# A change to a kernel

A Trainium2 kernel in raw Bass. Each change is traced through the code before it is run; then its result is given, and at the end why.

## The inputs

From the reference program:

~~~python
kernel_name = 'mk_xattn_ffn_d1_seqx_r2_b52df1'
~~~

The reference program's inputs, by name, type and shape:

~~~text
x: float32 [2, 1024, 2048]
pos_BxS: int32 [2, 1024]
ctx_1024: float32 [2, 2048, 512]
L0_xattn_attn_read_w: float32 [512, 3, 4]
L0_xattn_attn_read_g: float32 [1536]
L0_xattn_attn_read_b: float32 [1536]
L0_xattn_qkv_w: float32 [3, 512, 512]
L0_xattn_attn_wod_w: float32 [520, 512]
L0_xattn_attn_wab_w: float32 [112, 512]
L0_xattn_attn_wab_b: float32 [112]
L0_xattn_attn_du_w: float32 [512, 8]
L0_xattn_attn_du_b: float32 [512]
L0_xattn_mlp_read_w: float32 [512, 2, 4]
L0_xattn_mlp_read_g: float32 [1024]
L0_xattn_mlp_read_b: float32 [1024]
L0_xattn_mlp_wod_w: float32 [520, 2048]
L0_xattn_mlp_wab_w: float32 [112, 2048]
L0_xattn_mlp_wab_b: float32 [112]
L0_xattn_mlp_du_w: float32 [512, 8]
L0_xattn_mlp_du_b: float32 [512]
L0_ffn_A: float32 [8, 16, 2048]
L0_ffn_B: float32 [8, 2048, 16]
L0_ffn_Wr: float32 [8, 2048]
L0_ffn_br: float32 [8]
~~~

## The kernel

This version passes the check below. Parts that the changes do not touch are left out, as marked.

~~~python
from contextlib import ExitStack
import numpy as np
import concourse.bass as bass
from concourse import mybir
F32 = mybir.dt.float32
F32R = mybir.dt.float32r
BF16 = mybir.dt.bfloat16
I32 = mybir.dt.int32
ALU = mybir.AluOpType
ACT = mybir.ActivationFunctionType
AX_X = mybir.AxisListType.X
P = 128
B, L, D = 2, 1024, 2048
H, C = 512, 4
NH = 16
HD = H // NH
HALF = HD // 2
RH = 16
HS = H // RH
DR = 8
M = 2048
NE, RANK = 8, 16
EPS = 1e-5
SSM_EPS = 1e-5
T = B * L
NT = T // P
TPB = L // P
BLK = 512
TB = BLK // P
NBLK = T // BLK
DCH = D // P
HCH = H // P
MCH = M // P
NA = (C - 1) * RH
GATES = 2 * NA + RH
ABW = DR + GATES
WOD = H + ABW
RD1, RD2 = 3, 2
HPC = P // C
EW = NE * RANK
# ... lines 41 to 43 left out
class Engine:
    def __init__(self, e):
        self.e, self.met = e, {}
    def wait_ge(self, sem, value):
        if value > self.met.get(sem.name, 0):
            self.met[sem.name] = value
            self.e.wait_ge(sem, value)
class Steps:
    def __init__(self, sem):
        self.sem, self.n = sem, 0
    def then_inc(self, instruction):
        self.n += 1
        instruction.then_inc(self.sem, 1)
        return self.n
class Ring:
# ... lines 59 to 70 stand in the diff
        return self.sems[self.table[key][0]]
# ... lines 72 to 78 stand in the diff
            expA, expB, br, out):
    with ExitStack() as ctx:
        def sem(name):
            return ctx.enter_context(nc.semaphore(name))
        def sems(name, n):
            return [sem(f"{name}{k}") for k in range(n)]
        ps = ctx.enter_context(nc.psum_tensor("ps", [P, 8, 512], F32))
# ... lines 86 to 89 left out
        oT_d = dram("attention_out", [NT, P, HCH, P])
        win_d = dram("mlp_in_split", [2 * MCH, P, 2, HCH * P])
        hs_d = dram("hidden_after_attention", [NT, P, D])
        x2_d = dram("x_after_layer", [NT, P, D])
# ... lines 94 to 107 left out
        V, S, G = nc.vector, nc.scalar, nc.gpsimd
        pe, act, dve, pool, sp = (Engine(e) for e in (nc.tensor, nc.scalar, nc.vector, nc.gpsimd, nc.sync))
        dve_own, act_own, pool_own = (Steps(sem(n)) for n in ("dve_own", "act_own", "pool_own"))
        ident = sb("ident", [P, P])
        mhalf = sb("mhalf", [P, 4])
        rstd1 = sb("rstd1", [P, NT])
        nmr1 = sb("nmr1", [P, NT])
        keep = place[0]
        negm1 = sb("p_negmean", [P, NT])
# ... lines 117 to 183 left out
        low = [sb("e_low0", [P, EW + NE])]
# ... lines 185 to 195 left out
        hs = [sb(f"m_hs{k}", [P, D]) for k in range(3)]
        m_x = [sb("m_x", [P, D])]
        Ab = [sb(f"m_A{k}", [P, NA * HS]) for k in range(2)]
        outs2 = [sb(f"m_mlp_out{k}", [P, H]) for k in range(TB)]
        ab2 = [sb(f"m_mlp_ab{k}", [P, ABW]) for k in range(TB)]
        delta = [sb(f"m_delta{k}", [P, H]) for k in range(2)]
        tmp = [sb(f"m_tmp{k}", [P, H]) for k in range(2)]
        g1 = [sb(f"m_gate{k}", [P, 4, NA]) for k in range(2)]
# ... lines 204 to 207 left out
        tT = [sb(f"m_turned{k}", [P, BLK]) for k in range(2)]
# ... lines 209 to 218 left out
        yhi = sb("m_yhi", [P, RD2 * HCH, BLK], F32R)
        ylo = sb("m_ylo", [P, RD2 * HCH, BLK], F32R)
# ... lines 221 to 224 left out
        for k, start, end in ((2, yhi_place, hT_place), (3, hT_place, attend_end)):
# ... lines 226 to 228 left out
            else:
                hs.append(sb("m_first_hs", [P, D]))
            Ab.append(sb(f"m_first_A{k}", [P, NA * HS]))
            delta.append(sb(f"m_first_delta{k}", [P, H]))
            tmp.append(sb(f"m_first_tmp{k}", [P, H]))
            g1.append(sb(f"m_first_gate{k}", [P, 4, NA]))
# ... lines 235 to 237 left out
        hs += [sb(f"m_last_hs{k}", [P, D]) for k in range(2)]
        assert place[0] <= y2_end
        place[0] = yhi_place
        m_x.append(sb("m_last_x", [P, D]))
# ... lines 242 to 262 left out
        inv_ready, wide_ready, wide_turned, o_ready = (
            sem(n) for n in ("inv_ready", "wide_ready", "wide_turned", "o_ready"))
        oT_stored = sems("oT_stored", 2)
        raw_loaded, two_stored, two_ready = sems("raw_loaded", 2), sems("two_stored", 2), sem("two_ready")
        const2_loaded, rep2_loaded = (sem(n) for n in ("const2_loaded", "rep2_loaded"))
# ... lines 268 to 277 stand in the diff
            sem(n) for n in ("y2_ready", "turn2_mm", "yhi_ready", "ylo_ready"))
        wt_loaded = sems("wt_loaded", NW)
        mlp_mm, wod2_mm = sem("mlp_mm"), sem("wod2_mm")
        eA_loaded, eB_loaded = sem("eA_loaded"), sem("eB_loaded")
# ... lines 282 to 290 left out
        def project_pe():
# ... lines 292 to 298 left out
            def read(i):
# ... lines 300 to 351 left out
        def project_dve():
            n48 = DCH * RD1
            dve.wait_ge(rep1_loaded, 32)
            V.tensor_tensor(read1[:, :, :, :].rearrange("p a b c -> p (a b) c"),
                            wrep1[:, :].unsqueeze(2).broadcast_to([P, n48, HPC]),
                            p_spread[:, :].unsqueeze(1).broadcast_to([P, n48, HPC]), ALU.mult).then_inc(tables_ready, 1)
# ... lines 358 to 364 left out
            def read_a(i):
# ... lines 366 to 375 left out
                dve_own.then_inc(V.tensor_scalar(negm1[:, i:i + 1], p_mv[:, s, 0:1], -1.0, None, ALU.mult))
                V.tensor_scalar(p_mv[:, s, 2:3], p_mv[:, s, 1:2], EPS, None, ALU.add).then_inc(var1_ready, 1)
            def read_b(i):
# ... lines 379 to 383 left out
                V.scalar_tensor_tensor(
# ... lines 385 to 387 left out
                    op0=ALU.mult, op1=ALU.add).then_inc(z_ready, 1)
# ... lines 389 to 395 left out
                n = dve_own.then_inc(V.tensor_tensor(p_mv[:, s, 3:4], rstd1[:, i:i + 1], rstd1[:, i:i + 1], ALU.mult))
                dve_own.then_inc(V.tensor_tensor(nmr1[:, i:i + 1], rstd1[:, i:i + 1], negm1[:, i:i + 1], ALU.mult))
                dve.wait_ge(dve_own.sem, n)
                V.tensor_scalar(p_sc[:, s, 0, :], p_my[:, s, :, 1], p_mv[:, s, 3:4], EPS,
                                ALU.mult, ALU.add).then_inc(yvar1_ready, 1)
# ... lines 401 to 470 left out
        def project_act():
# ... lines 472 to 481 left out
            def turn(blk):
                act.wait_ge(scale1_loaded, 32)
                for k in range(0, RD1 * HCH, 2):
# ... lines 485 to 487 left out
                    S.activation(yT[:, k, :], ps[:, b, :], ACT.Identity, bias=bet1[:, k:k + 1],
                                 scale=gam1[:, k:k + 1]).then_inc(emptied[b], 1)
# ... lines 490 to 548 left out
        def project_sp():
# ... lines 550 to 552 left out
            def load(i):
# ... lines 554 to 786 left out
        def attend_act():
# ... lines 788 to 799 left out
            def turn(n):
                si, u, qt, heads = units[n]
                kept, q = kept_of(si), qt - sets[si][1]
                for p, part in enumerate(parts_of(n)):
# ... lines 804 to 809 left out
                    S.activation(kept[:, heads[j0]:heads[j1] + 1, k0:k1 + 1, P * q:P * q + P],
                                 ps[:, b, 0:P * len(part)].rearrange("p (a k b) -> p a k b", a=j1 + 1 - j0, b=P),
                                 ACT.Copy).then_inc(emptied[b], 1)
            def turn_sums(si):
# ... lines 814 to 816 left out
                S.activation(rT[:, 0:w], ps[:, b, 0:w], ACT.Copy).then_inc(emptied[b], 1)
# ... lines 818 to 826 left out
        def attend_pool():
            for n in range(NU):
                if n % 4 == 0 and n // 4 < 2 * MCH:
# ... lines 830 to 833 left out
                    m = pool_own.then_inc(G.tensor_scalar(w_two[s][:, 0, :], w_raw[s][:, :], 1.0, None, ALU.mult))
# ... lines 835 to 839 left out
        def load_head(n):
# ... lines 841 to 844 left out
            if n >= NS:
                sp.wait_ge(scores_mm, last_unit_of_head(n - NS) + 1)
# ... lines 847 to 850 left out
        def load_v(f4):
            b, h4 = divmod(f4, NH // 4)
            s = f4 % VR
            if f4 >= VR:
                sp.wait_ge(values_mm, 3 * (f4 - VR) + 3)
            move(a_v[s][:, :, :], v_d[b, :, :, P * h4:P * h4 + P]).then_inc(v_loaded[s], 16)
        def load_first_heads():
            sp.wait_ge(turn1_mm, 12 * NBLK)
            for s in range(2):
                sp.wait_ge(split_stored[s], 64 * 2 * (L // BLK))
                sp.wait_ge(v_stored[s], 16)
# ... lines 862 to 866 left out
        def attend_sp():
            for s in range(2):
                sp.wait_ge(split_stored[s], 64 * 2 * NBLK)
                sp.wait_ge(v_stored[s], 16 * (NBLK // 2))
            sp.wait_ge(v_mm, 4 * NBLK)
            def load_raw(u):
                if u < 2 * MCH:
                    sp.wait_ge(two_ready, u - 1)
                    move(w_raw[u % 2][:, :], mlp_inT[u]).then_inc(raw_loaded[u % 2], 16)
            def store_two(u):
                sp.wait_ge(two_ready, u + 1)
                move(win_d[u], w_two[u % 2][:, :, :]).then_inc(two_stored[u % 2], 16)
            def store_o(si):
                f4, q0, qn = sets[si]
                b, h4 = divmod(f4, NH // 4)
                sp.wait_ge(o_ready, si + 1)
                for q in range(qn):
                    move(oT_d[b * TPB + q0 + q, :, h4, :], a_oT[si % 2][:, P * q:P * q + P]).then_inc(oT_stored[si % 2], 16)
# ... lines 885 to 908 left out
        def prepare_sp():
# ... lines 910 to 913 left out
            for k, (wab, duw, dub) in enumerate(((wab1_b, du1T, du1_b), (wab2_b, du2T, du2_b))):
                sp.wait_ge(memsets_done, ZEROS + 4 * k + 1)
                move(duT[k][0:DR, :], duw).then_inc(const2_loaded, 16)
                move(duT[k][32:33, :], dub.unsqueeze(0)).then_inc(const2_loaded, 16)
                move(gates_b[k][:, DR:ABW], wab.unsqueeze(0).broadcast_to([P, GATES])).then_inc(const2_loaded, 16)
        def prepare_pool():
            for k in range(2):
                G.memset(duT[k][:, :], 0.0).then_inc(memsets_done, 1)
                G.memset(dlT[k][:, :], 0.0).then_inc(memsets_done, 1)
                pool.wait_ge(memsets_done, ZEROS + 4 * k + 2)
                G.memset(dlT[k][32:33, :], 1.0).then_inc(memsets_done, 1)
                pool.wait_ge(memsets_done, ZEROS + 4 * k + 3)
                G.memset(gates_b[k][:, 0:DR], 0.0).then_inc(memsets_done, 1)
        def prepare_dve():
            n32 = DCH * RD2
            dve.wait_ge(rep2_loaded, 32)
            V.tensor_tensor(read2[:, :, :, :].rearrange("p a b c -> p (a b) c"),
# ... lines 931 to 957 stand in the diff
            else:
                placed += [(A_BASE[i] + at, ("a", i, part, q)) for part, q, at in A_AT]
            placed += [(W_BASE[i] + at, ("w", i, part, q)) for part, q, at in W_AT]
            placed += [(E_BASE[i] + at, ("e", i, part, q)) for part, q, at in E_AT]
        order = [entry for at, entry in sorted(placed, key=lambda p: p[0])]
        lane_of, hs_of, lane_before, hs_before, number, hs_loads, quarter = {}, {}, {}, {}, {}, {}, {}
        on_lane, in_hs, made = {}, {}, {}
        stores = dict.fromkeys(range(6), 0)
        for what, i, part, q in order:
            if what in "aw":
                if part == "load":
                    if what == "a":
                        lane, h = (i, i) if i < TB else (0, 0)
                    elif i < NT - TB:
                        lane, h = 1, 1 + i % 2
# ... lines 973 to 982 stand in the diff
                assert q is not None or made[part, what] == i + 1
            if part == "turn" and what in "ae":
                quarter[what, i, q] = len(quarter)
        stored = {}
        for kind in "aw":
            count = {}
            for i in range(NT):
                h = hs_of[kind, i]
                count[h] = count.get(h, 0) + 16
                stored[kind, i] = count[h]
        def nth(part, what, i):
            return number[part, what, i]
        def nth_before(part, what, i):
            return number[(part, *lane_before[what, i])] if lane_before[what, i] else 0
        one = Ring([6, 7, 0, 1], emptied, {**dict.fromkeys(range(4), 0), 4: turned.count[4], 5: turned.count[5],
                                           6: PROJECT_EMPTIED, 7: turned.count[7]})
        for what, i, part, q in order:
            first = what == "a" and i < TB
            pair = 2 if first and i % 2 else 4
# ... lines 1002 to 1019 stand in the diff
                one.plan((what, i, "out", q))
            if what in "ts":
                one.plan((what, i, q))
            if what == "m" and part < 32:
                one.plan((what, i, part), part % 4)
            if what == "m" and part >= 32 and (part - 32) % MCH == 0:
                for b in range(4):
                    one.plan(("d", i, (part - 32) // MCH, b), b)
            if what == "m" and (i, part) == (NBLK - 1, 63):
                one.banks = [6, 7, 0, 1, 2, 3]
# ... lines 1030 to 1032 left out
        def wod2_count(blk, q2, k, e=1):
            return 17 * (2 * blk + q2) + k + 1 + (1 if k == MCH - 1 and e == 1 else 0)
        weights = []
        for what, i, part, q in order:
            if what == "a" and part == "wod":
# ... lines 1038 to 1040 left out
        weight_at = {key: n for n, key in enumerate(weights)}
        def used_weights(n):
            what, i, k = weights[n]
            if what == "w1":
                sp.wait_ge(write_mm, HCH * i + k + 1)
            elif k < 32:
                sp.wait_ge(mlp_mm, 32 * i + k + 1)
            else:
                sp.wait_ge(wod2_mm, wod2_count(i, (k - 32) // MCH, (k - 32) % MCH))
        def load_weights(n):
# ... lines 1051 to 1058 left out
            elif k < 32:
                g2, mc = UNITS[k]
                u = 2 * mc + g2
                sp.wait_ge(two_stored[u % 2], 16 * (u // 2 + 1))
# ... lines 1063 to 1073 left out
        def bank_of(*key):
            return ps[:, one.bank(key), :]
        def wait_for_bank(e, *key):
            e.wait_ge(one.sem(key), one.before(key))
        def wait_for_emptied(e, *key):
            e.wait_ge(one.sem(key), one.emptied(key))
        def turn_quarter(what, i, q):
            h = hs[hs_of["a" if what == "a" else "w", i]]
            pe.wait_ge(one.sem((what, i, "turn", q)), one.before((what, i, "turn", q)))
            for j in range(4):
                m = nc.tensor.transpose(bank_of(what, i, "turn", q)[:, P * j:P * j + P],
                                        h[:, P * (4 * q + j):P * (4 * q + j) + P], ident[:, :])
            m.then_inc(turnq_mm, 1)
        def write_pe(what, i, part, q):
# ... lines 1088 to 1090 left out
            if part == "wod" and what == "a":
                pe.wait_ge(oT_loaded[k], 16 if i < TB else 16 * (i - TB + 2))
                wait_for_bank(pe, what, i, "out")
                wait_for_bank(pe, what, i, "ab")
                for kc in range(HCH):
# ... lines 1096 to 1099 left out
                    m.then_inc(write_mm, 1)
            if part == "low":
                if what == "a":
                    wait_for_emptied(pe, what, i, "ab")
                else:
                    wait_for_emptied(pe, "d", i // TB, i % TB // 2, 2 * (i % 2) + 1)
                wait_for_bank(pe, what, i, "low")
                nc.tensor.transpose(ps[0:DR, one.bank((what, i, "low")), 0:P], ab_t[:, 0:DR],
                                    ident[:, :]).then_inc(low_mm, 1)
            if part == "delta":
                wait_for_emptied(pe, what, i, "low")
                pe.wait_ge(const2_loaded, 128)
                wait_for_bank(pe, what, i, "delta")
                nc.tensor.matmul(bank_of(what, i, "delta"), dlT[k][:, :], duT[w][:, :],
                                 start=True, stop=True).then_inc(delta_mm, 1)
            if part == "turn" and what == "a":
                pe.wait_ge(hs_ready, nth("sum", what, i))
                turn_quarter(what, i, q)
            if part == "read":
                pe.wait_ge(tables_ready, READ2)
                wait_for_emptied(pe, what, i, "turn", q)
                if q % 2 == 0:
                    wait_for_bank(pe, what, i, "read", q // 2)
# ... lines 1123 to 1125 left out
                    m = nc.tensor.matmul(bank_of(what, i, "read", q // 2)[:, q2 * (jj % 8):q2 * (jj % 8) + q2],
                                         tT[quarter[what, i, q] % 2][:, P * j:P * j + P],
                                         read2[:, jj, :, :].rearrange("p b c -> p (b c)"), start=True, stop=True)
                m.then_inc(quarter_used, 1)
        def expert_pe(i, part, q):
            if part == "turn":
                pe.wait_ge(x2_ready, i + 1)
                turn_quarter("e", i, q)
            if part == "down":
                pe.wait_ge(eA_loaded, 16)
                wait_for_emptied(pe, "e", i, "turn", q)
                if q == 0:
                    wait_for_bank(pe, "e", i, "down")
# ... lines 1139 to 1142 left out
                m.then_inc(quarter_used, 1)
            if part == "lowT":
                pe.wait_ge(elw_ready, i + 1)
                wait_for_bank(pe, "e", i, "lowT")
                nc.tensor.transpose(bank_of("e", i, "lowT")[:, 0:P], lw[i % 2][:, :], ident[:, :]).then_inc(elwT_mm, 1)
            if part == "out":
                pe.wait_ge(eB_loaded, 32)
                wait_for_emptied(pe, "e", i, "lowT")
# ... lines 1151 to 1161 left out
        def turn_pe(blk, k):
# ... lines 1163 to 1165 left out
            for q in range(TB):
                m = nc.tensor.transpose(bank_of("t", blk, k)[:, P * q:P * q + P],
                                        y2[q][:, o, P * hc:P * hc + P], ident[:, :])
            m.then_inc(turn2_mm, 1)
        def mlp_pe(blk, step):
            s = weights_needed("m", blk, step)
            if step < 32:
                g2, mc = UNITS[step]
                wait_for_bank(pe, "m", blk, step)
                for ic in range(HCH):
                    k = g2 * HCH + ic
                    pe.wait_ge(ylo_ready, 8 * blk + k + 1)
                    for p3, (wl, y) in enumerate(((0, yhi), (0, ylo), (1, yhi))):
                        m = nc.tensor.matmul(bank_of("m", blk, step), win[s][:, wl, ic, :], y[:, k, :],
# ... lines 1180 to 1194 left out
        def mix_pe():
            pe.wait_ge(exp_ready, NU)
            for b in (4, 5, 7):
                pe.wait_ge(emptied[b], turned.count[b])
            pe.wait_ge(o_ready, NSETS)
            for what, i, part, q in order:
                if what in "aw":
                    write_pe(what, i, part, q)
                elif what == "e":
                    expert_pe(i, part, q)
                elif what == "s":
                    sums_pe()
                elif what == "t":
# ... lines 1208 to 1219 stand in the diff
            out_t, ab_t = out_of(what, i)
            g, al = g1[k], ab_t[:, DR:DR + NA]
            A2 = Ab[k][:, :].rearrange("p (s n) -> p s n", s=HS)
            Ah = Ab[k][:, :].rearrange("p (h c) -> p h c", c=C - 1)
            h4 = hs[h][:, :].rearrange("p (h c) -> p h c", c=C)
            if part == "wod":
                dve.wait_ge(write_mm, HCH * (i + 1))
                dve.wait_ge(const2_loaded, 128)
                dve.wait_ge(memsets_done, CONSTS_SET)
                dve.wait_ge(low_mm, nth_before("low", what, i))
                V.tensor_tensor(ab_t[:, :], bank_of(what, i, "ab")[:, 0:ABW], gates_b[0][:, :],
                                ALU.add).then_inc(one.sem((what, i, "ab")), 1)
            if part == "low":
                dve.wait_ge(low_mm, nth("low", what, i))
                dve.wait_ge(delta_mm, nth_before("delta", what, i))
# ... lines 1235 to 1249 stand in the diff
                dve.wait_ge(dve_own.sem, n)
                n = dve_own.then_inc(V.tensor_tensor(g[:, 2, :], g[:, 3, :], ab_t[:, DR + NA:DR + 2 * NA], ALU.mult))
                dve.wait_ge(dve_own.sem, n)
            if part == "scale":
                bs = ab_t[:, DR + 2 * NA:ABW].unsqueeze(1).broadcast_to([P, HS, RH])
# ... lines 1255 to 1258 left out
                n = dve_own.then_inc(V.tensor_tensor(
                    tmp[k][:, :].rearrange("p (s r) -> p s r", s=HS),
                    delta[k][:, :].rearrange("p (s r) -> p s r", s=HS), bs, ALU.mult))
                dve.wait_ge(dve_own.sem, n)
                n = dve_own.then_inc(V.tensor_tensor(tmp[k][:, :], tmp[k][:, :], out_t[:, :], ALU.mult))
                dve.wait_ge(dve_own.sem, n)
                if what == "a":
                    dve.wait_ge(hs_scaled, i + 1)
                else:
# ... lines 1268 to 1274 stand in the diff
                dve.wait_ge(dve_own.sem, n)
                n = dve_own.then_inc(V.tensor_tensor(
                    Ah, Ah, out_t[:, :].unsqueeze(2).broadcast_to([P, H, C - 1]), ALU.mult))
# ... lines 1278 to 1285 stand in the diff
                    yv = bank_of(what, i, "read", a).rearrange("p (j o h) -> p j o h", o=RD2, h=HPC)
                    dve.wait_ge(quarter_used, quarter[what, i, 2 * a + 1] + 1)
                    for o in range(RD2):
                        n = dve_own.then_inc(V.bn_stats(m_st[:, c, o, a, :], yv[:, :, o, :]))
                dve.wait_ge(dve_own.sem, n)
                dve.wait_ge(y2_ready, i - TB + 1)
                for o in range(RD2):
                    n = dve_own.then_inc(V.bn_aggr(m_my[:, c, o, :], m_st[:, c, o, :, :]))
                dve.wait_ge(dve_own.sem, n)
                V.tensor_scalar(m_sc[:, c, 0, :], m_my[:, c, :, 1], EPS, None, ALU.add).then_inc(yvar2_ready, 1)
            if part == "norm":
                c = i % TB
                dve.wait_ge(yrstd2_ready, i + 1)
                V.scalar_tensor_tensor(out=m_sc[:, c, 2, :], in0=m_my[:, c, :, 0], scalar=-1.0, in1=m_sc[:, c, 1, :],
                                       op0=ALU.mult, op1=ALU.mult).then_inc(yscale2_ready, 1)
        def expert_dve(i, part, q):
            X, m, s = hs[hs_of["w", i]], e_mv[i % 4], i % 2
            r = e_rt[s]
            if part == "stats":
                dve.wait_ge(x2_ready, i + 1)
                for a in range(4):
                    c = dve_own.then_inc(V.bn_stats(e_st[s][:, a, :], X[:, 512 * a:512 * a + 512]))
                dve.wait_ge(dve_own.sem, c)
                c = dve_own.then_inc(V.bn_aggr(m[:, 0:2], e_st[s][:, :, :]))
# ... lines 1310 to 1317 stand in the diff
                wait_for_emptied(dve, "s", 0, None)
                V.scalar_tensor_tensor(out=low[s][:, :], in0=asum[:, :], scalar=m[:, 2:3],
                                       in1=bank_of("e", i, "down")[:, 0:EW + NE], op0=ALU.mult,
                                       op1=ALU.add).then_inc(one.sem(("e", i, "down")), 1)
                wait_for_emptied(dve, "e", i, "down")
                dve.wait_ge(erstd_ready, i + 1)
                dve.wait_ge(eB_loaded, 32)
                c = dve_own.then_inc(V.scalar_tensor_tensor(
                    out=r[:, 0, :], in0=low[s][:, EW:EW + NE], scalar=m[:, 4:5], in1=brb[:, :],
# ... lines 1327 to 1333 stand in the diff
                c = dve_own.then_inc(V.tensor_scalar(r[:, 2, :], r[:, 1, :], m[:, 7:8], SCALE, ALU.mult, ALU.mult))
                dve.wait_ge(dve_own.sem, c)
                dve.wait_ge(elwT_mm, i - 1)
                V.scalar_tensor_tensor(
                    out=lw[s][:, :].rearrange("p (e r) -> p e r", e=NE),
                    in0=low[s][:, 0:EW].rearrange("p (e r) -> p e r", e=NE), scalar=m[:, 4:5],
                    in1=r[:, 2, :].unsqueeze(2).broadcast_to([P, NE, RANK]),
                    op0=ALU.mult, op1=ALU.mult).then_inc(elw_ready, 1)
            if part == "out":
                dve.wait_ge(eout_mm, 4 * i + q + 1)
                V.tensor_tensor(X[:, 512 * q:512 * q + 512], bank_of("e", i, "out", q), X[:, 512 * q:512 * q + 512],
                                ALU.add).then_inc(one.sem(("e", i, "out", q)), 1)
        def sums_dve():
            dve.wait_ge(sums_mm, 4)
            V.tensor_copy(asum[:, :], bank_of("s", 0, None)[:, 0:EW + NE]).then_inc(one.sem(("s", 0, None)), 1)
        def turn_dve(blk, k):
            dve.wait_ge(turn2_mm, 8 * blk + k + 1)
            dve.wait_ge(ylo_ready, 8 * blk + k - 1)
            V.tensor_scalar(yraw[k % 2][:, :], bank_of("t", blk, k), gam2[:, k:k + 1], bet2[:, k:k + 1],
                            ALU.mult, ALU.add).then_inc(one.sem(("t", blk, k)), 1)
        def mlp_dve(blk, step):
            if step < 32:
                g2, mc = UNITS[step]
                if g2 == 1:
# ... lines 1358 to 1363 left out
                    V.tensor_tensor(hT[:, mc, :], silu[mc % 2][:, :], bank_of("m", blk, step),
                                    ALU.mult).then_inc(one.sem(("m", blk, step)), 1)
                return
            q2, k = divmod(step - 32, MCH)
            if k == MCH - 1:
                for e in range(2):
                    q = 2 * q2 + e
                    dve.wait_ge(wod2_mm, wod2_count(blk, q2, k, e))
                    dve.wait_ge(low_mm, nth("low", "w", (blk - 1) * TB + q) if blk else nth("low", "a", q))
                    V.tensor_tensor(ab2[q][:, :], ps[:, 2 * e + 1, 0:ABW], gates_b[1][:, :],
                                    ALU.add).then_inc(emptied[2 * e + 1], 1)
        def mix_dve():
            attend_is_over(dve)
            dve.wait_ge(turned.sem(("sums", NSETS - 1)), turned.emptied(("sums", NSETS - 1)))
            for what, i, part, q in order:
# ... lines 1379 to 1381 left out
                    expert_dve(i, part, q)
                elif what == "s":
                    sums_dve()
                elif what == "t":
# ... lines 1386 to 1398 stand in the diff
            out_t, ab_t = out_of(what, i)
            g, al = g1[k], ab_t[:, DR:DR + NA]
            if part == "wod":
                act.wait_ge(write_mm, HCH * (i + 1))
                act.wait_ge(hs_ready, nth_before("sum", what, i))
                S.activation(out_t[:, :], bank_of(what, i, "out"), ACT.Copy).then_inc(one.sem((what, i, "out")), 1)
# ... lines 1405 to 1412 stand in the diff
                if what == "a":
                    wait_for_emptied(act, what, i, "ab")
                else:
                    wait_for_emptied(act, "d", i // TB, i % TB // 2, 2 * (i % 2) + 1)
                act.wait_ge(hs_ready, nth_before("sum", what, i))
                n = act_own.then_inc(S.activation(g[:, 0, :], al, ACT.Abs))
                act.wait_ge(act_own.sem, n)
                n = act_own.then_inc(S.activation(g[:, 0, :], g[:, 0, :], ACT.Exp, scale=-1.0))
                act.wait_ge(act_own.sem, n)
                S.activation(g[:, 0, :], g[:, 0, :], ACT.Ln, bias=1.0).then_inc(soft_ready, 1)
            if part == "scale":
                if what == "a":
                    act.wait_ge(hs_loaded[h], hs_loads[what, i])
                    S.activation(hs[h][:, :], hs[h][:, :], ACT.Identity, bias=nmr1[:, i:i + 1],
                                 scale=rstd1[:, i:i + 1]).then_inc(hs_scaled, 1)
# ... lines 1428 to 1434 stand in the diff
                act.wait_ge(turn2_mm, 8 * (i // TB))
                for a in range(2):
                    yv = bank_of(what, i, "read", a).rearrange("p (j o h) -> p j o h", o=RD2, h=HPC)
                    for o in range(RD2):
                        m = S.activation(y2[c][:, o, 256 * a:256 * a + 256].rearrange("p (j h) -> p j h", h=HPC),
                                         yv[:, :, o, :], ACT.Identity, bias=m_sc[:, c, 2, o:o + 1],
                                         scale=m_sc[:, c, 1, o:o + 1])
                        if (a, o) == (1, 0):
                            m.then_inc(y2_ready, 1)
                    if a == 0:
                        m.then_inc(one.sem((what, i, "read", a)), 1)
# ... lines 1446 to 1452 stand in the diff
                S.activation(r[:, 1, :], r[:, 0, :], ACT.Exp, bias=m[:, 5:6],
                             accum_out=m[:, 6:7]).then_inc(eexp_ready, 1)
            if part == "lowT":
                act.wait_ge(elwT_mm, i + 1)
                act.wait_ge(eout_mm, 4 * (i - 1))
                S.activation(lT[i % 2][:, :], bank_of("e", i, "lowT")[:, 0:P], ACT.Copy).then_inc(
                    one.sem(("e", i, "lowT")), 1)
        def turn_act(blk, k):
# ... lines 1461 to 1464 left out
            S.activation(yhi[:, k, :], yraw[k % 2][:, :], ACT.Copy).then_inc(yhi_ready, 1)
        def mlp_act(blk, step):
            if step < 32:
                g2, mc = UNITS[step]
                if g2 == 0 and mc % 2:
                    act.wait_ge(ylo_ready, 8 * (blk + 1))
                    for m in (mc - 1, mc):
# ... lines 1472 to 1475 left out
                        S.activation(silu[m % 2][:, :], bank_of("m", blk, u), ACT.Silu).then_inc(
                            one.sem(("m", blk, u)), 1)
                    S.preload_act_table_set(ACT_SET)
                return
            q2, k = divmod(step - 32, MCH)
            if k == MCH - 1:
                for e in range(2):
                    q = 2 * q2 + e
                    act.wait_ge(wod2_mm, wod2_count(blk, q2, k, e))
                    act.wait_ge(hs_ready, nth("sum", "w", (blk - 1) * TB + q) if blk else nth("sum", "a", q))
                    S.activation(outs2[q][:, :], ps[:, 2 * e, :], ACT.Copy).then_inc(emptied[2 * e], 1)
        def mix_act():
            attend_is_over(act)
            for what, i, part, q in order:
                if what in "aw":
                    write_act(what, i, part, q)
                elif what == "e":
                    expert_act(i, part, q)
                elif what == "t":
                    turn_act(i, q)
# ... lines 1496 to 1524 stand in the diff
                G.tensor_tensor(m_sc[:, c, 1, :], m_sc[:, c, 0, :], mhalf[:, 0:RD2], ALU.pow).then_inc(yrstd2_ready, 1)
        def expert_pool(i, part, q):
            if part == "stats":
                m = e_mv[i % 4]
                pool.wait_ge(evar_ready, i + 1)
                G.tensor_tensor(m[:, 4:5], m[:, 3:4], mhalf[:, 0:1], ALU.pow).then_inc(erstd_ready, 1)
        def turn_pool(blk, k):
            pool.wait_ge(yhi_ready, 8 * blk + k + 1)
            G.tensor_tensor(ylo[:, k, :], yraw[k % 2][:, :], yhi[:, k, :].bitcast(F32), ALU.subtract).then_inc(ylo_ready, 1)
        def mix_pool():
            attend_is_over(pool)
            for k in (2, 3):
                G.memset(dlT[k][:, :], 0.0).then_inc(memsets_done, 1)
                pool.wait_ge(memsets_done, CONSTS_SET + 2 * (k - 2) + 1)
                G.memset(dlT[k][32:33, :], 1.0).then_inc(memsets_done, 1)
                pool.wait_ge(memsets_done, CONSTS_SET + 2 * (k - 2) + 2)
            G.memset(e_ones[:, :], 1.0).then_inc(memsets_done, 1)
# ... lines 1542 to 1546 left out
                elif what == "t":
                    turn_pool(i, q)
        def x_place(i):
            return 1 if i in (13, 15) else 0
        x_loads = {i: 16 * sum(1 for j in range(i + 1) if x_place(j) == x_place(i)) for i in range(NT)}
# ... lines 1552 to 1559 stand in the diff
                sp.wait_ge(oT_stored[si % 2], oT_count[si])
# ... lines 1561 to 1569 stand in the diff
                        sp.wait_ge(turnq_mm, quarter["a", j, 3] + 1)
                        sp.wait_ge(hs_stored[h], stored["a", j])
                    else:
                        sp.wait_ge(out_stored[h], stored["w", j])
                if h >= 4:
                    sp.wait_ge(turn2_mm, 8 * NBLK)
                if what == "w":
                    sp.wait_ge(hs_stored[hs_of["a", i]], stored["a", i])
                move(hs[h][:, :], x[i] if what == "a" else hs_d[i]).then_inc(hs_loaded[h], 16)
            if part == "loadx":
                x_at = x_place(i)
                if x_at:
                    sp.wait_ge(mlp_mm, 32 * NBLK)
                earlier = [j for j in range(i) if x_place(j) == x_at]
                if earlier:
                    sp.wait_ge(x2_ready, earlier[-1] + 1)
                move(m_x[x_at][:, :], x[i]).then_inc(mx_loaded[x_at], 16)
            if part == "turn" and q == 0:
                sp.wait_ge(hs_ready, nth("sum", what, i))
                move(hs_d[i], hs[h][:, :]).then_inc(hs_stored[h], 16)
            if part == "wod":
                for kc in range(HCH):
                    load_weights(weight_at["w1", i, kc] + NW)
        def expert_sp(i, part, q):
            if part == "store":
                h = hs_of["w", i]
                for k in range(4):
                    wait_for_emptied(sp, "e", i, "out", k)
                move(out[i], hs[h][:, :]).then_inc(out_stored[h], 16)
        def mix_sp():
            attend_is_over(sp)
            for what, i, part, q in order:
# ... lines 1602 to 1607 left out
                elif what == "t" and (i, q) == (0, 0):
                    move(wA[:, :, :], expA).then_inc(eA_loaded, 16)
                    move(wB[:, :], expB).then_inc(eB_loaded, 16)
                    move(brb[:, :], br.unsqueeze(0).broadcast_to([P, NE])).then_inc(eB_loaded, 16)
            for i in range(NT):
                sp.wait_ge(out_stored[hs_of["w", i]], stored["w", i])
# ... lines 1614 to 1696 left out
~~~

## The check

Each version is built for the chip and then run in the instruction-level simulator with its race detector on. The run must end, and the outputs must be finite and agree with the reference within bounds. A version can fail by a data race, a semaphore race, a deadlock, NaN or inf, wrong values, a read of memory that it has not written, or a refusal by the build. The simulator fills memory that was never written with NaN and refuses most reads of bytes that still belong to an earlier tile.

## Change 1, to the kernel above

~~~diff
--- before.py
+++ after.py
@@ -59,12 +59,12 @@
     def __init__(self, banks, emptied, counts=None):
         self.banks, self.sems, self.turn, self.table = banks, emptied, 0, {}
         self.count = counts if counts is not None else dict.fromkeys(banks, 0)
-    def plan(self, key, b=None):
+    def plan(self, key, b=None, readers=1):
         if b is None:
             b = self.banks[self.turn % len(self.banks)]
             self.turn += 1
-        self.table[key] = (b, self.count[b])
-        self.count[b] += 1
+        self.table[key] = (b, self.count[b], readers)
+        self.count[b] += readers
     def bank(self, key):
         return self.table[key][0]
     def sem(self, key):
@@ -72,7 +72,7 @@
     def before(self, key):
         return self.table[key][1]
     def emptied(self, key):
-        return self.table[key][1] + 1
+        return self.table[key][1] + self.table[key][2]
 def program(nc, x, xT, pos, inv_freq, ident_in, causal_in, spread_in,
             read1_in, gamma1_in, beta1_in, qkvT, wod1T, wab1_b, du1T, du1_b,
             read2_in, gamma2_in, beta2_in, mlp_inT, wod2T, wab2_b, du2T, du2_b,
@@ -268,10 +268,10 @@
         oT_loaded, hs_loaded, mx_loaded = sems("oT_loaded", 4), sems("hs_loaded", 6), sems("mx_loaded", 2)
         hs_stored, out_stored = sems("hs_stored", 4), sems("out_stored", 6)
         write_mm = sem("write_mm")
-        low_mm, delta_mm, soft_ready, dsp_ready, outer_ready, A_ready = (
-            sem(n) for n in ("low_mm", "delta_mm", "soft_ready", "dsp_ready", "outer_ready", "A_ready"))
-        hs_scaled, skip_ready, gated_ready, hs_ready, turnq_mm, quarter_used = (
-            sem(n) for n in ("hs_scaled", "skip_ready", "gated_ready", "hs_ready", "turnq_mm", "quarter_used"))
+        low_mm, delta_mm, soft_ready, outer_ready, A_ready = (
+            sem(n) for n in ("low_mm", "delta_mm", "soft_ready", "outer_ready", "A_ready"))
+        hs_scaled, skip_ready, hs_ready, turnq_mm, quarter_used = (
+            sem(n) for n in ("hs_scaled", "skip_ready", "hs_ready", "turnq_mm", "quarter_used"))
         yvar2_ready, yrstd2_ready, yscale2_ready, x2_ready = (
             sem(n) for n in ("yvar2_ready", "yrstd2_ready", "yscale2_ready", "x2_ready"))
         y2_ready, turn2_mm, yhi_ready, ylo_ready = (
@@ -931,27 +931,27 @@
                             wrep2[:, :].unsqueeze(2).broadcast_to([P, n32, HPC]),
                             m_spread[:, :].unsqueeze(1).broadcast_to([P, n32, HPC]), ALU.mult).then_inc(tables_ready, 1)
         CONSTS_SET, LOWS_SET, ONES_SET = ZEROS + 8, ZEROS + 12, ZEROS + 13
-        A_AT = [("load", None, -1), ("wod", None, 0), ("low", None, 1), ("delta", None, 2), ("gates", None, 4),
-                ("scale", None, 5), ("sum", None, 7), ("turn", 0, 10), ("turn", 1, 10), ("read", 0, 11),
-                ("turn", 2, 11), ("read", 1, 12), ("turn", 3, 12), ("read", 2, 13), ("read", 3, 13),
-                ("stats", None, 14), ("norm", None, 15)]
-        W_AT = [("load", None, -3), ("low", None, 0), ("delta", None, 1), ("loadx", None, 2), ("gates", None, 3),
-                ("scale", None, 4), ("sum", None, 6), ("x", None, 8)]
-        E_AT = [("stats", None, 10), ("turn", 0, 10.2), ("turn", 1, 11), ("down", 0, 12.2), ("turn", 2, 12.4),
-                ("down", 1, 13.2), ("turn", 3, 13.4), ("down", 2, 14.2), ("down", 3, 14.6), ("router", None, 15.2),
-                ("lowT", None, 17), ("out", 0, 18), ("out", 1, 18.5), ("out", 2, 19), ("out", 3, 19.5),
-                ("store", None, 20)]
-        FIRST_AT = [("load", None, -100), ("wod", None, 0), ("low", None, 1), ("delta", None, 2), ("gates", None, 3),
-                    ("scale", None, 4), ("sum", None, 5), ("turn", 0, 6), ("turn", 1, 6.5), ("read", 0, 7),
-                    ("turn", 2, 7), ("read", 1, 7.5), ("turn", 3, 7.5), ("read", 2, 8), ("read", 3, 8.5),
-                    ("stats", None, 9), ("norm", None, 10)]
-        A_BASE = {i: 64 * (i // TB - 1) + (15 * (i % TB) if i < 2 * TB else 16 * (i % TB) - 4) for i in range(TB, NT)}
+        A_AT = [("loado", None, -2), ("wod", None, 0), ("low", None, 2), ("delta", None, 4), ("load", None, 4.2),
+                ("gates", None, 6), ("scale", None, 7), ("sum", None, 8), ("turn", 0, 12), ("turn", 1, 12.5),
+                ("read", 0, 13.5), ("turn", 2, 14), ("read", 1, 14.5), ("turn", 3, 15), ("read", 2, 15.5),
+                ("read", 3, 16.5), ("stats", None, 17.5), ("norm", None, 19)]
+        W_AT = [("load", None, -3), ("low", None, 0), ("delta", None, 1.6), ("loadx", None, 2), ("gates", None, 4),
+                ("scale", None, 5), ("sum", None, 6), ("x", None, 8)]
+        E_AT = [("stats", None, 8.5), ("turn", 0, 10), ("turn", 1, 10.5), ("down", 0, 12), ("turn", 2, 12.5),
+                ("down", 1, 13), ("turn", 3, 13.5), ("down", 2, 14), ("down", 3, 15), ("router", None, 16),
+                ("weigh", None, 17.2), ("lowT", None, 18.5), ("out", 0, 20), ("out", 1, 20.5), ("out", 2, 21.5),
+                ("out", 3, 22), ("store", None, 23)]
+        FIRST_AT = [("loado", None, -100), ("load", None, -99.9), ("wod", None, 0), ("low", None, 1),
+                    ("delta", None, 2), ("gates", None, 3), ("scale", None, 4), ("sum", None, 5), ("turn", 0, 6),
+                    ("turn", 1, 6.5), ("read", 0, 7), ("turn", 2, 7), ("read", 1, 7.5), ("turn", 3, 7.5),
+                    ("read", 2, 8), ("read", 3, 8.5), ("stats", None, 9), ("norm", None, 10)]
+        A_BASE = {i: 64 * (i // TB - 1) + (11 * (i % TB) if i < 2 * TB else 16 * (i % TB) - 13.3) for i in range(TB, NT)}
         W_BASE = {i: 64 * (i // TB) + 48 + 16 * (i % TB) for i in range(NT - TB)}
         W_BASE.update({12: 240, 13: 242, 14: 256, 15: 258})
-        E_BASE = {**W_BASE, 13: 245, 15: 260}
+        E_BASE = {**W_BASE, 13: 245.5, 15: 261}
         placed = [(40, ("s", 0, "sum", None))]
         placed += [(64 * blk + step, ("m", blk, step, None)) for blk in range(NBLK) for step in range(64)]
-        placed += [(64 * blk - .5, ("t", blk, "turn", k)) for blk in range(NBLK) for k in range(RD2 * HCH)]
+        placed += [(64 * blk - (8.5 - k if blk else .5), ("t", blk, "turn", k)) for blk in range(NBLK) for k in range(RD2 * HCH)]
         for i in range(NT):
             if i < TB:
                 placed += [(-200 + 3 * i + at, ("a", i, part, q)) for part, q, at in FIRST_AT]
@@ -973,10 +973,13 @@
                     else:
                         lane, h = ((1, 1), (0, 4), (1, 2), (0, 5))[i % TB]
                     lane_of[what, i], hs_of[what, i] = lane, h
-                    lane_before[what, i], hs_before[what, i] = on_lane.get(lane), in_hs.get(h)
-                    on_lane[lane] = in_hs[h] = (what, i)
+                    hs_before[what, i] = in_hs.get(h)
+                    in_hs[h] = (what, i)
                     hs_loads[what, i] = hs_loads.get(h, 0) + 16
                     hs_loads[h] = hs_loads[what, i]
+                if part == "gates":
+                    lane_before[what, i] = on_lane.get(lane_of[what, i])
+                    on_lane[lane_of[what, i]] = (what, i)
                 made[part] = made.get(part, 0) + 1
                 number[part, what, i] = made[part]
                 made[part, what] = made.get((part, what), 0) + 1
@@ -1002,18 +1005,18 @@
             if what == "t" and (i, q) == (0, 0):
                 one.banks = [6, 7]
             if what == "a" and part == "wod":
-                one.plan((what, i, "out"), pair)
-                one.plan((what, i, "ab"), pair + 1)
+                one.plan((what, i, "out"), pair if first else None)
+                one.plan((what, i, "ab"), pair + 1 if first else None)
             if what in "aw" and part == "low":
                 one.plan((what, i, part))
             if what in "aw" and part == "delta":
-                one.plan((what, i, part), None if first else 5)
+                one.plan((what, i, part), readers=2)
             if what in "ae" and part == "turn":
                 one.plan((what, i, "turn", q))
             if what == "a" and part == "read" and q % 2 == 0:
                 one.plan((what, i, "read", q // 2), pair + q // 2)
             if what == "e" and part == "down" and q == 0:
-                one.plan((what, i, "down"), 4)
+                one.plan((what, i, "down"), 5)
             if what == "e" and part == "lowT":
                 one.plan((what, i, "lowT"))
             if what == "e" and part == "out":
@@ -1208,12 +1211,6 @@
                     turn_pe(i, q)
                 else:
                     mlp_pe(i, part)
-        def keep_quarter_dve(what, i, q):
-            n = quarter[what, i, q]
-            if n % 2 == 0:
-                dve.wait_ge(turnq_mm, n + 1)
-                dve.wait_ge(quarter_used, n - 1)
-                V.tensor_copy(tT[0][:, :], bank_of(what, i, "turn", q)).then_inc(one.sem((what, i, "turn", q)), 1)
         def write_dve(what, i, part, q):
             k = lane_of[what, i]
             h = hs_of[what, i]
@@ -1235,15 +1232,22 @@
                 dve.wait_ge(memsets_done, LOWS_SET)
                 V.tensor_copy(dlT[k][0:DR, :], ps[0:DR, one.bank((what, i, "low")), 0:P]
                               ).then_inc(one.sem((what, i, "low")), 1)
+            if part == "delta":
+                dve.wait_ge(delta_mm, nth("delta", what, i))
+                V.tensor_scalar(delta[k][:, :], bank_of(what, i, "delta"), 0.0, None, ALU.max).then_inc(
+                    one.sem((what, i, "delta")), 1)
             if part == "gates":
+                wait_for_emptied(dve, what, i, "delta")
                 dve.wait_ge(soft_ready, 2 * nth("delta", what, i) - 1)
-                dve.wait_ge(outer_ready, nth_before("gates", what, i))
-                V.scalar_tensor_tensor(out=delta[k][:, :], in0=bank_of(what, i, "delta"), scalar=0.0, in1=tmp[k][:, :],
-                                       op0=ALU.max, op1=ALU.add).then_inc(one.sem((what, i, "delta")), 1)
+                dve_own.then_inc(V.tensor_tensor(delta[k][:, :], delta[k][:, :], tmp[k][:, :], ALU.add))
                 dve.wait_ge(soft_ready, 2 * nth("delta", what, i))
-                V.scalar_tensor_tensor(out=g[:, 1, :], in0=al, scalar=0.0, in1=g[:, 0, :],
-                                       op0=ALU.max, op1=ALU.add).then_inc(dsp_ready, 1)
-                dve.wait_ge(dsp_ready, nth("gates", what, i))
+                n = dve_own.then_inc(V.scalar_tensor_tensor(out=g[:, 1, :], in0=al, scalar=0.0, in1=g[:, 0, :],
+                                                            op0=ALU.max, op1=ALU.add))
+                dve.wait_ge(dve_own.sem, n)
+                A3 = Ab[k][:, :].rearrange("p (s r c) -> p s r c", s=HS, r=RH)
+                dl3 = delta[k][:, :].rearrange("p (s r) -> p s r", s=HS).unsqueeze(3).broadcast_to([P, HS, RH, C - 1])
+                sp3 = g[:, 1, :].rearrange("p (r c) -> p r c", r=RH).unsqueeze(1).broadcast_to([P, HS, RH, C - 1])
+                V.tensor_tensor(A3, dl3, sp3, ALU.mult).then_inc(outer_ready, 1)
                 n = dve_own.then_inc(V.tensor_scalar(g[:, 2, :], g[:, 1, :], -1.0, -SSM_EPS, ALU.mult, ALU.add))
                 dve.wait_ge(dve_own.sem, n)
                 n = dve_own.then_inc(V.reciprocal(g[:, 3, :], g[:, 2, :]))
@@ -1268,7 +1272,8 @@
                     dve.wait_ge(hs_loaded[h], hs_loads[what, i])
                 V.tensor_tensor(h4[:, :, C - 1], h4[:, :, C - 1], tmp[k][:, :], ALU.add).then_inc(skip_ready, 1)
             if part == "sum":
-                dve.wait_ge(gated_ready, nth("scale", what, i))
+                dve.wait_ge(A_ready, nth("scale", what, i))
+                dve_own.then_inc(V.tensor_tensor(h4[:, :, 0:C - 1], h4[:, :, 0:C - 1], Ah, ALU.mult))
                 n = dve_own.then_inc(V.scalar_tensor_tensor(
                     out=A2, in0=A2, scalar=1.0, in1=g[:, 2, :].unsqueeze(1).broadcast_to([P, HS, NA]),
                     op0=ALU.subtract, op1=ALU.mult))
@@ -1278,8 +1283,11 @@
                 dve.wait_ge(dve_own.sem, n)
                 dve.wait_ge(skip_ready, nth("scale", what, i))
                 V.tensor_tensor(h4[:, :, 0:C - 1], h4[:, :, 0:C - 1], Ah, ALU.add).then_inc(hs_ready, 1)
-            if part == "turn":
-                keep_quarter_dve(what, i, q)
+            if part == "x":
+                x_at = x_place(i)
+                dve.wait_ge(hs_ready, nth("sum", what, i))
+                dve.wait_ge(mx_loaded[x_at], x_loads[i])
+                V.tensor_tensor(hs[h][:, :], hs[h][:, :], m_x[x_at][:, :], ALU.add).then_inc(x2_ready, 1)
             if part == "stats":
                 c = i % TB
                 for a in range(2):
@@ -1310,8 +1318,6 @@
                 dve.wait_ge(dve_own.sem, c)
                 dve_own.then_inc(V.tensor_scalar(m[:, 2:3], m[:, 0:1], -1.0, None, ALU.mult))
                 V.tensor_scalar(m[:, 3:4], m[:, 1:2], EPS, None, ALU.add).then_inc(evar_ready, 1)
-            if part == "turn":
-                keep_quarter_dve("e", i, q)
             if part == "router":
                 dve.wait_ge(quarter_used, quarter["e", i, 3] + 1)
                 dve.wait_ge(evar_ready, i + 1)
@@ -1327,7 +1333,7 @@
                     op0=ALU.mult, op1=ALU.add))
                 dve.wait_ge(dve_own.sem, c)
                 V.tensor_reduce(m[:, 5:6], r[:, 0, :], AX_X, ALU.max, negate=True).then_inc(emax_ready, 1)
-            if part == "lowT":
+            if part == "weigh":
                 dve.wait_ge(eexp_ready, i + 1)
                 c = dve_own.then_inc(V.reciprocal(m[:, 7:8], m[:, 6:7]))
                 dve.wait_ge(dve_own.sem, c)
@@ -1386,13 +1392,11 @@
                     turn_dve(i, q)
                 else:
                     mlp_dve(i, part)
-        def keep_quarter_act(what, i, q):
+        def keep_quarter(what, i, q):
             n = quarter[what, i, q]
-            if n % 2:
-                act.wait_ge(turnq_mm, n + 1)
-                act.wait_ge(quarter_used, n - 1)
-                S.activation(tT[1][:, :], bank_of(what, i, "turn", q), ACT.Copy).then_inc(
-                    one.sem((what, i, "turn", q)), 1)
+            act.wait_ge(turnq_mm, n + 1)
+            act.wait_ge(quarter_used, n - 1)
+            S.activation(tT[n % 2][:, :], bank_of(what, i, "turn", q), ACT.Copy).then_inc(one.sem((what, i, "turn", q)), 1)
         def write_act(what, i, part, q):
             k = lane_of[what, i]
             h = hs_of[what, i]
@@ -1405,8 +1409,8 @@
             if part == "delta":
                 act.wait_ge(delta_mm, nth("delta", what, i))
                 act.wait_ge(skip_ready, nth_before("scale", what, i))
-                n = act_own.then_inc(S.activation(tmp[k][:, :], bank_of(what, i, "delta"), ACT.Abs))
-                act.wait_ge(act_own.sem, n)
+                S.activation(tmp[k][:, :], bank_of(what, i, "delta"), ACT.Abs).then_inc(one.sem((what, i, "delta")), 1)
+                wait_for_emptied(act, what, i, "delta")
                 n = act_own.then_inc(S.activation(tmp[k][:, :], tmp[k][:, :], ACT.Exp, scale=-1.0))
                 act.wait_ge(act_own.sem, n)
                 S.activation(tmp[k][:, :], tmp[k][:, :], ACT.Ln, bias=1.0).then_inc(soft_ready, 1)
@@ -1428,7 +1432,7 @@
                 act.wait_ge(outer_ready, nth("gates", what, i))
                 S.activation(Ab[k][:, :], Ab[k][:, :], ACT.Exp, scale=-1.0).then_inc(A_ready, 1)
             if part == "turn":
-                keep_quarter_act(what, i, q)
+                keep_quarter(what, i, q)
             if part == "norm":
                 c = i % TB
                 act.wait_ge(yscale2_ready, i + 1)
@@ -1446,7 +1450,7 @@
                 m.then_inc(one.sem((what, i, "read", 1)), 1)
         def expert_act(i, part, q):
             if part == "turn":
-                keep_quarter_act("e", i, q)
+                keep_quarter("e", i, q)
             if part == "router":
                 m, r = e_mv[i % 4], e_rt[i % 2]
                 act.wait_ge(emax_ready, i + 1)
@@ -1496,29 +1500,6 @@
                 elif what == "m":
                     mlp_act(i, part)
         def write_pool(what, i, part, q):
-            k = lane_of[what, i]
-            h = hs_of[what, i]
-            if part == "gates":
-                A3 = Ab[k][:, :].rearrange("p (s r c) -> p s r c", s=HS, r=RH)
-                dl3 = delta[k][:, :].rearrange("p (s r) -> p s r", s=HS).unsqueeze(3).broadcast_to([P, HS, RH, C - 1])
-                sp3 = g1[k][:, 1, :].rearrange("p (r c) -> p r c", r=RH).unsqueeze(1).broadcast_to([P, HS, RH, C - 1])
-                pool.wait_ge(dsp_ready, nth("gates", what, i))
-                pool.wait_ge(hs_ready, nth_before("sum", what, i))
-                G.tensor_tensor(A3, dl3, sp3, ALU.mult).then_inc(outer_ready, 1)
-            if part == "scale":
-                Ah = Ab[k][:, :].rearrange("p (h c) -> p h c", c=C - 1)
-                h4 = hs[h][:, :].rearrange("p (h c) -> p h c", c=C)
-                pool.wait_ge(A_ready, nth("scale", what, i))
-                if what == "a":
-                    pool.wait_ge(hs_scaled, i + 1)
-                else:
-                    pool.wait_ge(hs_loaded[h], hs_loads[what, i])
-                G.tensor_tensor(h4[:, :, 0:C - 1], h4[:, :, 0:C - 1], Ah, ALU.mult).then_inc(gated_ready, 1)
-            if part == "x":
-                x_at = x_place(i)
-                pool.wait_ge(hs_ready, nth("sum", what, i))
-                pool.wait_ge(mx_loaded[x_at], x_loads[i])
-                G.tensor_tensor(hs[h][:, :], hs[h][:, :], m_x[x_at][:, :], ALU.add).then_inc(x2_ready, 1)
             if part == "stats":
                 c = i % TB
                 pool.wait_ge(yvar2_ready, i + 1)
@@ -1552,8 +1533,7 @@
         def load_oT(i):
             k = lane_of["a", i]
             if i >= TB:
-                before = lane_before["a", i][1] if lane_before["a", i][0] == "a" else 0
-                sp.wait_ge(write_mm, HCH * (before + 1))
+                sp.wait_ge(write_mm, HCH * (1 if i == TB else i))
             b, qt = divmod(i, TPB)
             for f4 in range(4 * b, 4 * b + 4):
                 si = 3 * f4 + (0 if qt < 4 else qt // 2 - 1)
@@ -1561,9 +1541,9 @@
             move(f_oT[k], oT_d[i]).then_inc(oT_loaded[k], 16)
         def write_sp(what, i, part, q):
             h = hs_of[what, i]
+            if part == "loado":
+                load_oT(i)
             if part == "load":
-                if what == "a":
-                    load_oT(i)
                 if hs_before[what, i]:
                     kind, j = hs_before[what, i]
                     if kind == "a":
~~~

### Trace

1. Hunks in order.
- `Ring.plan` stores a third field `readers`; `emptied` returns before + readers.
- Semaphores `dsp_ready` and `gated_ready` go.
- The schedule tables change: new parts `loado` and `weigh`, new A_BASE and E_BASE, and, for every block but the first, `t` spread over 64·blk−8.5+k.
- `lane_before` is recorded at `gates`, `hs_before` still at `load`.
- Later `out`/`ab` move to the ring, all `delta` go to the ring with two readers, and expert `down` moves from bank 4 to bank 5.
- DVE loses the even quarters to ACT. It gains a `delta` read, the outer product into `Ab`, the gating multiply and the `x` add; Pool loses those three.
- ACT's `delta` now increments the bank semaphore. `load_oT` has its own position, and its `write_mm` count is written differently.

2. Ring counts. A delta planned at count c stores (b, c, 2), and the bank count becomes c+2. DVE's `ALU.max` and ACT's `ACT.Abs` each add 1. ACT's `wait_for_emptied(act, what, i, "delta")` and the DVE wait in `gates` both need c+2, which neither increment reaches alone. PE writes the bank's next key only at c+2. No wait names c+1, so either arrival order gives the same meaning.

3. Do the two delta readers collide? Both wait for `delta_mm`, and nothing orders `V.tensor_scalar(delta[k], bank_of(...))` against `S.activation(tmp[k], bank_of(...), ACT.Abs)`. They read one bank over all quadrants. Before, DVE read after `soft_ready`, so after ACT. The Trainium skill's PSUM page counts ScalarE-read against VectorE-read on one bank × quadrant as a collision on silicon. No byte is written by either, so an ordinary race (one write at least) is absent. Whether this simulator's detector treats two reads as a bank conflict is not shown by any printed line. This stays open as a risk.

4. delta and tmp on DVE and ACT. DVE writes `delta[k]`; the in-place add waits for the emptied count, covering the max, and for `soft_ready` 2n−1, covering tmp. The outer product waits for `dve_own` n, whose count includes the add and the softplus. ACT's Exp after Abs is covered by the emptied wait. ACT's overwrite of tmp waits for `skip_ready` of the lane's previous item. All closed by printed waits.

5. `Ab`, hs and the gating. DVE writes `A3` with `outer_ready`; ACT's Exp waits for it; DVE's `sum` waits for `A_ready`. Does the gating see scaled hs? DVE's earlier `scale` part waited for `hs_scaled` or `hs_loaded`. The multiply reads `Ah`, then `A2` is overwritten with no wait between: a write after a read on one in-order engine, whose next operation starts only once the pipe empties by the skill's VectorE page. That page's warning concerns read after write. The later h4 add comes after `dve_own` n, which counts the multiply as well. `A3`'s operands have three free dims on `tensor_tensor`, all in SBUF: legal.

6. `x` on DVE waits for `hs_ready` and `mx_loaded`. SP's reload of `m_x` waits for `x2_ready`. `stats` at 8.5 follows `x` at 8; tile 13 has x at 250 and stats at 254.

7. Lanes. Later a tiles use lane 0. Tiles 4 to 7 start at 0, 11, 22, 33: the next wod at 11 follows sum at 8, so lane parts do not interleave. Tile 8 starts at 50.7, tile 7's sum is at 41. w tiles use lane 1, 16 apart, sum at +6. At the end w12 (240) and w14 (256) have lane 1, w13 (242) and w15 (258) lane 0, after a15 (sum 170.7). `lane_of` is set at `load` (+4.2), before `gates` (+6) reads it; emission happens later, so wod's use of it is sound.

8. hs loads. a5 loads hs[0] at 15.2, after a4's turn 3 at 15; spacing 16 gives more room. w12 reloads hs[1] at 237, after w10's store at 231. w14 loads hs[2] at 253, after w11's store at 247. Each waits for `out_stored` or `hs_stored` plus `turnq_mm`. `load_oT` for tile 4 waits HCH·1 (tile 0 had slot 0), tile 5 waits HCH·5 (tile 4), tile 15 HCH·15: all correct.

9. Quarters. `quarter` is numbered by turns, while `quarter_used` counts uses, so the orders must agree. With w base phase 0 mod 16: e turns 10, 10.5, 12.5, 13.5 and downs 12 to 15. The a base has phase 2.7: turns 14.7, 15.2, 16.7, 17.7, reads 16.2, 17.2, 18.2, 19.2. Both orders are e0..e3, a0..a3. Turn n needs n−1 uses: a0 at 14.7 needs e2's use at 14; a1 at 15.2 needs e3's at 15. e13's turns 255.5, 256 follow e12's downs 254, 255; e15's turn 0 at 271 needs e14's down 2 at 270. The ACT wait `n - 1` is met by earlier positions.

10. Bank 5. Read 1 holds it from A+15.5 to norm A+19, phase 2.2 to 5.7; down holds it from 12 to router at 16. Disjoint. Tiles 4 to 7 leave by 52, w0's down begins at 60. At the end the intervals are 252–256, 257.5–261.5, 268–272, 273–277. No PE wait points forward, so no deadlock there.

11. Block edges. Norms of tiles 7, 11, 15 fall at 52, 117.7, 181.7; `t` starts at 55.5, 119.5, 183.5. `t` at 55.5 follows the mlp uses of `yhi` at steps below 32. The guards in `turn_act` are left out. Ring banks 6 and 7 serve out, ab, low, delta, turns, sums, lowT and out quarters; each is drained in its own part, so alternation cannot jam.

12. Expert. `weigh` at 17.2 follows router at 16 and precedes lowT at 18.5. e12's weigh 257.2 precedes e13's router 261.5, and e14's router (272) follows e12's lowT. `elwT_mm`, i−1 guards `lw`. ab2[0] is rewritten at 111, after w3's scale at 101; ab2[2] at 127, after w3 too.

13. Weighing. Counts, lanes, positions and removed semaphores agree wherever printed. The riskiest new access is the pair of delta reads; bytes are safe through `wait_for_emptied`, and only a read-against-read bank check would refuse them. The forecast is a pass, with a bank conflict as the rival.

Verdict before the run: it passes the check (chance of passing: 66 in 100).

### Result

The version failed with a data race.

~~~text
PsumBankConflict: PSUM bank conflict (core 0): Activation READ(ps) and the earlier DVE READ(ps) both use PSUM bank 7, partitions 0-31, and nothing orders them: the earlier instruction is DVE instruction #851 and engine Activation is only synchronized with DVE instructions through #850.
Prior Instruction I-12849 : DVE TensorScalarPtr wait:S[delta_mm]>=1 out=[dt.float32@m_delta0_177_set:[[512, 128], [1, 512]]] in=[dt.float32@ps_set+3584:[[4096, 128], [1, 512]], 0] op0=AluOpType.max reverse0=False op1=AluOpType.bypass reverse1=False apply_transpose=False is_tensor_scalar_addr=False is_scalar_tensor_tensor=False is_tensor_tensor_scan=False negate_second_output=False  update:S[bank_emptied7]++1
Current Instruction I-9636 : ACT Activation wait:S[delta_mm]>=1 out=[dt.float32@m_tmp0_179_set:[[512, 128], [1, 512]]] in=[dt.float32@ps_set+3584:[[4096, 128], [1, 512]], 0, 1, 0] func=ActivationFunctionType.Abs  update:S[bank_emptied7]++1
~~~

## Trying a fix

Step 3 left this open: ACT instruction I-9636 (Abs) and DVE instruction I-12849 (max) both wait only for delta_mm>=1 and read PSUM bank 7. A repair must order the reads; ACT can wait for DVE's increment, count c+1.

~~~diff
--- before.py
+++ after.py
@@ -1409,4 +1409,5 @@
             if part == "delta":
                 act.wait_ge(delta_mm, nth("delta", what, i))
+                act.wait_ge(one.sem((what, i, "delta")), one.before((what, i, "delta")) + 1)
                 act.wait_ge(skip_ready, nth_before("scale", what, i))
                 S.activation(tmp[k][:, :], bank_of(what, i, "delta"), ACT.Abs).then_inc(one.sem((what, i, "delta")), 1)
~~~

PE writes the bank only at count c, so c+1 can come only from DVE's max; ACT's own increment to c+2 follows its wait. The reads are ordered, and later waits for c+2 keep their meaning. DVE's max needs only delta_mm and earlier positions, so no cycle appears. The remaining risk is a second fault hidden behind this early stop, in the moved schedule or in left-out lines. Chance of passing: 77 in 100.

The patched version passed the check.

The run confirms that the one added ACT wait orders `Abs` after DVE's max and that the whole check then passes; the patched version was not run on a chip. This cures the fault: two unordered reads became one order. It fixes the order, DVE first and ACT second; both readers and the two-reader count stay. The `delta_mm` wait beside it is now implied by DVE's increment. The opposite order, with DVE's max waiting for ACT's increment at c+1, would order the two reads as well.

## Why change 1 failed

The Trainium skill's PSUM page decides the case: two engines must not touch one bank and quadrant unordered, reads included. The two-reader count orders what waits for both reads, such as the bank's next write, ACT's Exp and DVE's add in `gates`; it does not order the reads with each other. In the passing kernel DVE read the bank in `gates`, after `soft_ready` at 2n−1, which ACT raises two instructions after `Abs`.

A chip would likely be harmed (not run): the page measured overlapping ScalarE and VectorE reads raising `PSUM_COLLISION`, with mostly wrong data.

The trace in hindsight. Step 3 found the very pair and the missing order, then left it open with "Whether this simulator's detector treats two reads as a bank conflict is not shown". The check's list names a data race without speaking of PSUM banks; the result reports the bank conflict as one, and the page that step 3 itself cited counts reads against reads as a collision.

Step 13 then let safe bytes weigh more: "bytes are safe through `wait_for_emptied`". Step 2's remark that either arrival order gives the same meaning holds for the counts only; freedom of order was itself the fault.

Step 5 closed the write after the gating read on the pipe emptying. The VectorE page adds that an operation that is not held starts earlier, so that reason was too strong. Those lines also stand in the patched version, whose pass settles nothing about the chip. The positions recounted in steps 7 and 10 hold.

To carry over. When a change adds or moves an access to a PSUM bank that another engine also accesses in the same quadrant, look for a wait, or a chain of waits, that orders the two accesses themselves, even if both only read. A semaphore count that makes the next writer wait for both does not do so.
